# A change to a kernel

A Trainium2 kernel in raw Bass. Each change is traced through the code before it is run; then its result is given, and at the end why.

## The inputs

The reference program's inputs, by name, type and shape:

~~~text
x: float32 [64, 64, 256]
ctx_1024: float32 [64, 256, 256]
mask_BxS2_bf1: bool [64, 256]
L0_xattn_Wq: float32 [256, 256]
L0_xattn_bq: float32 [256]
L0_xattn_Wk: float32 [256, 256]
L0_xattn_bk: float32 [256]
L0_xattn_Wv: float32 [256, 256]
L0_xattn_bv: float32 [256]
L0_xattn_Wo: float32 [256, 256]
L0_xattn_bo: float32 [256]
L0_attn_w_qkv: float32 [256, 768]
L0_attn_proj_matrix: float32 [16, 16, 64]
L0_attn_w_out: float32 [256, 256]
L0_attn_b_out: float32 [256]
L0_ffn_ln1_w: float32 [256]
L0_ffn_c_attn_w: float32 [256, 768]
L0_ffn_c_proj_w: float32 [256, 256]
L0_ffn_ln2_w: float32 [256]
L0_ffn_router_w: float32 [256, 8]
L0_ffn_w1: float32 [256, 4096]
L0_ffn_w2: float32 [4096, 256]
~~~

## The kernel

This version passes the check below. Parts that the changes do not touch are left out, as marked.

~~~python
from contextlib import ExitStack
import concourse.bass as bass
from concourse import mybir
import numpy as np
F32 = mybir.dt.float32
U32 = mybir.dt.uint32
BF16 = mybir.dt.bfloat16
U8 = mybir.dt.uint8
ALU = mybir.AluOpType
ACT = mybir.ActivationFunctionType
AX = mybir.AxisListType
P = 128
B, SQ, D = 64, 64, 256
SK = 256
NH, HD = 16, 16
C = D // P
NP_ = NH // 2
FEAT = 64
E, FF = 8, 512
FB = FF // P
TILES = B * SQ // P
SLOTS = 2
ITERS = TILES // SLOTS
TOP = 2
ROWS = TOP * B * SQ
BLOCKS = ROWS // P + E
XW = D + 4
# ... lines 28 to 49 stand in the diff
             + ["var3", "xn3", "kB", "vB", "s3A", "m3A", "d3A", "s3B", "m3B", "d3B", "sumA", "sumB", "r3", "o3", "x3"]
             + ["var4", "xn4", "lg", "top", "ix", "ixf", "oh", "dl", "gate", "rk", "meta"])
POOL_STEPS = ["rs1", "xb1", "rs2", "xb2", "rs0", "rs3", "rs4", "sum", "copy", "sent"]
EPE_STEPS = ["xT", "up", "hT", "down"]
# ... lines 54 to 62 stand in the diff
             ("kpB", "dve", "kpB"), ("qpA", "dve", "qpA"), ("qpB", "dve", "qpB"), ("kvA", "act", "kv"),
             ("kvB", "dve", "kv"), ("aoA", "dve", "ao"), ("aoB", "dve", "ao"), ("aT2", "act", "aT2"),
             ("w2", "dve", "x2")]
# ... lines 66 to 71 stand in the diff
    def __init__(self, name, sems, steps):
# ... lines 73 to 75 left out
    def tick(self, u, name):
        assert self.steps[self.at[u] % len(self.steps)] == name, (name, self.steps[self.at[u] % len(self.steps)])
        self.at[u] += 1
        return self.sems[u], 1
    def done(self, u, name, i, bank=None):
        count = self.steps.index(name)
        if bank is not None and engine_that_reads(bank) == self.name:
            count = max(count, freed_at(bank, self.steps))
        return self.sems[u], i * len(self.steps) + self.credits[u] + count + 1
    def done_before(self, u, name, i):
        return self.sems[u], i * len(self.steps) + self.credits[u] - len(self.steps) + self.steps.index(name) + 1
# ... lines 87 to 93 left out
def build(nc, x, ctxT, mask, wq, bq, wk, bk, wv, bv, wo, bo, wqkv, proj, wout, bout, ln1, wattn, wproj, ln2,
          router, w1, w2, ident_d, hmask_d, causal_d, iota_d, before_d, earlier_d, row_d, dst_d, sorted_d, base_d, result_d, out):
    with ExitStack() as ctx:
        def sb(name, shape, dt=F32):
            return ctx.enter_context(nc.sbuf_tensor(name, shape, dt))
        def per_slot(name, shape, dt=F32):
            return [sb(f"{name}_{u}", shape, dt) for u in range(SLOTS)]
# ... lines 101 to 107 stand in the diff
        Wqkv, Wattn = (sb(n, [P, C, 3 * D]) for n in ("Wqkv", "Wattn"))
        Wout, Wproj = (sb(n, [P, C, D]) for n in ("Wout", "Wproj"))
        PB = sb("PB", [P, C, 8 * FEAT])
        Wr = sb("Wr", [P, C, E])
        before = sb("before", [P, P], BF16)
        ones_b = sb("ones_b", [P, P], BF16)
        earlier = sb("earlier", [P, E, E])
        W1 = sb("W1", [P, C, E * FF])
        W2 = sb("W2", [P, E * FB, D])
        bqT, bkT, bvT, ln1T, ln2T = (sb(n, [P, C]) for n in ("bqT", "bkT", "bvT", "ln1T", "ln2T"))
        bo_b, bout_b = (sb(n, [P, D]) for n in ("bo_b", "bout_b"))
        mhalf = sb("mhalf", [P, 1])
        x_in = per_slot("x_in", [P, D])
        ctxs = per_slot("ctxs", [P, C, 2, SK])
        mraw = per_slot("mraw", [P, 2, SK], U8)
        madd = per_slot("madd", [P, 2, SK])
# ... lines 124 to 130 left out
        qs = per_slot("qs", [P, C, P])
        qB = per_slot("qB", [P, 4, C, 2, 2, SQ])
        kT = per_slot("kT", [P, C, 2, SK])
# ... lines 134 to 141 stand in the diff
        at = xn
        qk = [pb[u][2][:, :, :].rearrange("p b (c t) -> p (b c) t", t=P) for u in range(SLOTS)]
        VW = NP_ * 34 + 30
        v2 = per_slot("v2", [P, 2, VW])
        kvb = per_slot("kvb", [P, 2, VW])
        kB = per_slot("kB", [P, C, 2, 8, SQ])
# ... lines 148 to 154 stand in the diff
        sc = [pb[u][0][:, 1, :] for u in range(SLOTS)]
        pos = per_slot("pos", [P, TOP], U32)
        dst = per_slot("dst", [P, TOP])
        used = sb("used", [P, E])
        first = sb("first", [P, E])
# ... lines 160 to 164 left out
        pbf = [[pb[u][r][:, :, :].rearrange("p a b -> p (a b)") for r in range(3)] for u in range(SLOTS)]
        ring = [[ctx.enter_context(nc.psum_tensor(f"ring{r}_{u}", [P, 512], F32)) for r in range(RING)]
# ... lines 167 to 175 left out
        ye = [(x_in[u], xres[u])[h] for u, h in VS]
        where = [sb(f"where_{v}", [P, 1], U32) for v in range(ESLOTS)]
        yd = [half_of(kT[u][:, :, :, :].rearrange("p a b c -> p (a b c)"), h, TOP * D) for u, h in VS]
# ... lines 179 to 185 stand in the diff
        block_loaded = [sem(f"block_loaded{v}") for v in range(ESLOTS)]
        result_sent = [sem(f"result_sent{v}") for v in range(ESLOTS)]
        tile_loaded = [sem(f"tile_loaded{v}") for v in range(ESLOTS)]
        first_added = [sem(f"first_added{v}") for v in range(ESLOTS)]
        second_added = [sem(f"second_added{v}") for v in range(ESLOTS)]
        out_stored = [sem(f"out_stored{v}") for v in range(ESLOTS)]
# ... lines 192 to 197 left out
        zeroed = sem("zeroed")
        ones_set = sem("ones_set")
        x_loaded = [sem(f"x_loaded{u}") for u in range(SLOTS)]
        ctx_loaded = [sem(f"ctx_loaded{u}") for u in range(SLOTS)]
        mask_loaded = [sem(f"mask_loaded{u}") for u in range(SLOTS)]
# ... lines 203 to 207 left out
        pe_ = Progress("pe", [sem(f"pe_steps{u}") for u in range(SLOTS)], PE_STEPS)
        act_ = Progress("act", [sem(f"act_steps{u}") for u in range(SLOTS)], ACT_STEPS)
        dve_ = Progress("dve", [sem(f"dve_steps{u}") for u in range(SLOTS)], DVE_STEPS)
        pool_ = Progress("pool", [sem(f"pool_steps{u}") for u in range(SLOTS)], POOL_STEPS)
        engine_of = {"act": act_, "dve": dve_}
        def bank(u, name):
            return ring[u][GROUP_AT[name] % RING]
        def reader_of(name):
            return engine_of[engine_that_reads(name)]
        def bank_free(u, name, i):
            engine = reader_of(name)
            return engine.sems[u], i * len(engine.steps) + engine.credits[u] + freed_at(name, engine.steps) + 1
        CHAIN = 10 + 21
        ITERS_WRITTEN = 2
        def in_turn(engine, half):
            half(0, 0, None, None)
            with engine.Fori(0, ITERS - 1) as i:
                half(1, i, 0, i)
                half(0, i + 1, 1, i)
# ... lines 227 to 286 stand in the diff
                for v in range(ESLOTS):
                    sp.wait_ge(*edve_.done_before(v, "y", i))
                    sp.sem_inc(sp_wait_taken, 1)
                    sp.dma_start(xs[v], sorted_d[bass.ds((i * ESLOTS + v) * P, P), :]).then_inc(block_loaded[v], 16)
            for v in range(ESLOTS):
                sp.wait_ge(*epool_.done(v, "sent", BLOCKS // ESLOTS - 1))
# ... lines 293 to 303 left out
        def _(pool):
# ... lines 305 to 319 left out
            for u in range(SLOTS):
                for b in range(2):
                    ones = v2[u][SQ * b:SQ * b + SQ, b, 0:NP_ * 34].rearrange("p (h w) -> p h w", w=17)[:, :, 16:17]
                    pool.memset(ones, 1.0).then_inc(zeroed, 1)
            for u in range(SLOTS):
# ... lines 325 to 331 stand in the diff
            def add_bias(u, i, n, src, bias):
                pool.tensor_tensor(xres[u][:, :], src[u][:, :], bias[:, :], ALU.add).then_inc(*pool_.tick(u, f"xb{n}"))
            def add_blocks(u, i):
                pool.tensor_tensor(xb[u][:, 0:D], xb[u][:, 0:D], xa[u][:, :], ALU.add).then_inc(*pool_.tick(u, "sum"))
# ... lines 336 to 349 left out
            def half(f, fi, s, si):
                def first(step, *args):
                    if f is not None:
                        step(f, fi, *args)
                def second(step, *args):
                    if s is not None:
                        step(s, si, *args)
# ... lines 357 to 362 left out
                first(rstd, 2)
# ... lines 364 to 369 stand in the diff
                    pool.wait_ge(*edve_.done(v, "y", i))
                    pool.sem_inc(pool_wait_taken, 1)
                    pool.indirect_dma_start(result_d, bass.IndirectOffsetOnAxis(ap=where[v][:, 0:1], axis=0), ye[v][:, :], None,
# ... lines 373 to 382 left out
        def _(pe):
            for u in range(SLOTS):
# ... lines 385 to 391 stand in the diff
                pe.wait_ge(*engine.done(u, step, i, bank=name))
                if reader_of(name) is not engine:
                    pe.wait_ge(*bank_free(u, name, i))
# ... lines 395 to 397 left out
            def features(u, name, col, w, w0, rhs, n):
                for c in range(C):
                    m = pe.matmul(bank(u, name)[:, col:col + n], w[:, c, w0:w0 + P], rhs(c),
                                  start=c == 0, stop=c == C - 1)
                return m
            def project_out(u, i, name, w, step, engine):
                pe.wait_ge(*engine.done(u, step, i, bank=name))
                if reader_of(name) is not engine:
                    pe.wait_ge(*bank_free(u, name, i))
# ... lines 407 to 428 stand in the diff
                pe.wait_ge(*act_.done(u, "xT1", i, bank="q1"))
                if reader_of("q1") is not act_:
                    pe.wait_ge(*bank_free(u, "q1", i))
# ... lines 432 to 578 left out
            def a_pair(u, i, p):
                if p + 2 < NP_:
                    a_scores(u, i, p + 2)
# ... lines 582 to 587 stand in the diff
                        step(f, fi, *args)
# ... lines 589 to 597 stand in the diff
                first(a_q)
# ... lines 599 to 614 left out
                second(c_pv)
# ... lines 616 to 622 stand in the diff
                second(d_route)
# ... lines 624 to 626 left out
            pe.wait_ge(experts_in, 32)
            with pe.Fori(0, BLOCKS // ESLOTS) as i:
# ... lines 629 to 664 left out
                e3 = e_up(3)
# ... lines 666 to 672 left out
        def _(act):
            for u in range(SLOTS):
                act.sem_inc(act_.sems[u], act_.credits[u])
                act.sem_inc(stored[u], 16)
# ... lines 677 to 683 stand in the diff
                src = bank(u, name)
                if scale is None:
                    a = act.activation(dst[:, :, :].rearrange("p c t -> p (c t)"), src[:, 0:C * P], ACT.Copy)
                else:
# ... lines 688 to 703 stand in the diff
                act.wait_ge(*pe_.done(u, "q1", i))
                for c in range(C):
                    a = act.activation(qs[u][:, c, :], bank(u, "q1")[:, c * P:(c + 1) * P], ACT.Identity,
                                       bias=bqT[:, c:c + 1])
                a.then_inc(*act_.tick(u, "q1"))
                act.wait_ge(*act_.done(u, "q1", i))
# ... lines 710 to 716 stand in the diff
            def b_out_t(u, i):
# ... lines 718 to 722 left out
            def d_x_t(u, i):
                copy_out(u, i, "xT4", xT[u], ln2T)
            def d_store(u, i):
                act.wait_ge(*dve_.done(u, "gate", i))
# ... lines 727 to 737 stand in the diff
                act.activation(pT[u][p % 2][:, :, :].rearrange("p a b -> p (a b)"), bank(u, f"pT{p}")[:, :],
                               ACT.Copy).then_inc(*act_.tick(u, f"pT{p}"))
# ... lines 740 to 750 left out
            def b_kv(u, i):
                act.wait_ge(*pe_.done(u, "kvA", i))
                src = bank(u, "kvA")[:, :].rearrange("p (j b w) -> p b j w", j=4, b=2)
                dst = kvb[u][:, :, 0:4 * 34].rearrange("p b (j w) -> p b j w", w=34)
# ... lines 755 to 758 left out
            def c_q(u, i):
                act.wait_ge(*pe_.done(u, "qk3", i))
                act.activation(qk[u][:, :, :].rearrange("p c t -> p (c t)"), bank(u, "qk3")[:, :],
                               ACT.Copy).then_inc(*act_.tick(u, "qk3"))
                act.wait_ge(*act_.done(u, "qk3", i))
# ... lines 764 to 775 stand in the diff
                    act.activation(pT[u][n][:, :, :].rearrange("p a b -> p (a b)"), bank(u, name)[:, :],
                                   ACT.Copy).then_inc(*act_.tick(u, name))
# ... lines 778 to 783 stand in the diff
                        step(f, fi, *args)
# ... lines 785 to 798 stand in the diff
                first(a_exp, 2)
# ... lines 800 to 812 left out
                first(a_exp, 7)
# ... lines 814 to 819 stand in the diff
                first(b_qk)
# ... lines 821 to 846 left out
        def _(dve):
            for u in range(SLOTS):
                dve.sem_inc(dve_.sems[u], dve_.credits[u])
                if u:
# ... lines 851 to 857 stand in the diff
            def link(u, i, ins):
                ins.then_inc(chain_links[u], 1)
                chained[u] += 1
                dve.wait_ge(chain_links[u], i * CHAIN + u * 3 * CHAIN + (chained[u] - 1) % CHAIN + 1)
# ... lines 862 to 867 left out
            def normalize(u, i, n, src, dst=xn):
                dve.wait_ge(*pool_.done(u, f"rs{n}", i))
                dve.tensor_scalar(dst[u][:, 0:D], src[:, 0:D], mv[u][:, 0:1], mv[u][:, 3:4], ALU.subtract,
                                  ALU.mult).then_inc(*dve_.tick(u, f"xn{n}"))
            def a_stats(u, i):
                dve.wait_ge(x_loaded[u], (i + 1) * 16)
                stats(u, i, 1, x_in[u])
# ... lines 875 to 888 stand in the diff
                dve.sem_inc(wait_taken, 1)
# ... lines 890 to 900 stand in the diff
                dve.wait_ge(*dve_.done(u, f"ri{p}", i))
# ... lines 902 to 937 left out
            def b_kv(u, i):
                dve.wait_ge(*pe_.done(u, "kvB", i))
                src = bank(u, "kvB")[:, :].rearrange("p (j b w) -> p b j w", j=4, b=2)
                dst = kvb[u][:, :, 4 * 34:8 * 34].rearrange("p b (j w) -> p b j w", w=34)
# ... lines 942 to 988 left out
            def c_keys(u, i):
                dve.wait_ge(*act_.done(u, "qk3", i))
# ... lines 991 to 997 stand in the diff
                src = bank(u, "v3")[:, :].rearrange("p (b j h d) -> p b j h d", b=2, j=NP_, h=2)
                dst = vB[u][:, :, 0:D].rearrange("p b (j h d) -> p b j h d", j=NP_, h=2)
# ... lines 1000 to 1003 left out
            def heads(ap):
                return ap.rearrange("p (h k) -> p h k", k=SQ)
            def c_max(u, i):
                for n, half in enumerate("AB"):
                    dve.wait_ge(*pe_.done(u, f"s3{half}", i))
                    dve.tensor_tensor(heads(pbf[u][n]), heads(bank(u, f"s3{half}")[:, :]),
# ... lines 1010 to 1020 stand in the diff
                    dve.wait_ge(*act_.done(u, f"e3{half}", i))
                    dve.tensor_reduce(su[u][:, 8 * n:8 * n + 8], heads(pbf[u][n]), AX.X,
                                      ALU.add).then_inc(*dve_.tick(u, f"sum{half}"))
                dve.wait_ge(*dve_.done(u, "sumB", i))
                dve.reciprocal(ri[u][:, :], su[u][:, :]).then_inc(*dve_.tick(u, "r3"))
# ... lines 1026 to 1038 left out
            def d_top(u, i):
                g = gt[u]
                dve.wait_ge(*pe_.done(u, "rt", i))
                dve.tensor_copy(g[:, 0:8], bank(u, "rt")[:, 0:E]).then_inc(*dve_.tick(u, "lg"))
                dve.wait_ge(*dve_.done(u, "lg", i))
                dve.sem_inc(wait_taken, 1)
                dve.max(g[:, 8:16], g[:, 0:8]).then_inc(*dve_.tick(u, "top"))
                dve.wait_ge(*dve_.done(u, "top", i))
                dve.sem_inc(wait_taken, 1)
                dve.max_index(gix[u][:, :], g[:, 8:16], g[:, 0:8]).then_inc(*dve_.tick(u, "ix"))
# ... lines 1049 to 1059 stand in the diff
                dve.wait_ge(*act_.done(u, "eg", i))
                link(u, i, dve.tensor_scalar(g[:, 33:34], g[:, 32:33], 1.0, None, ALU.add))
                link(u, i, dve.reciprocal(xb[u][:, D:D + 1], g[:, 33:34]))
                dve.tensor_tensor(xb[u][:, D + 1:D + 2], xb[u][:, D:D + 1], g[:, 32:33],
                                  ALU.mult).then_inc(*dve_.tick(u, "gate"))
            def d_place(u, i):
                s, r = sc[u], rk[u]
                end, over, over2, new, skip, ahead = (s[:, n * E:(n + 1) * E] for n in range(6))
                at_, hop = s[:, 48:64], s[:, 64:80]
# ... lines 1069 to 1071 left out
                dve.tensor_copy(r[:, :], bank(u, "rk")[:, 0:2 * TOP * E]).then_inc(*dve_.tick(u, "rk"))
# ... lines 1073 to 1087 left out
                dve.tensor_tensor(hop[:, 0:E], over, ahead, ALU.mult)
                link(u, i, dve.scalar_tensor_tensor(out=used[:, :], in0=new, scalar=-float(P), in1=end, op0=ALU.mult, op1=ALU.add))
                dve.tensor_reduce(hop[:, E:E + 1], new, AX.X, ALU.add)
# ... lines 1091 to 1097 stand in the diff
                dve.wait_ge(*pool_.done(u, "copy", i))
                for k in range(TOP):
                    last = xr[u][k][:, D:XW].bitcast(U32)
# ... lines 1101 to 1106 left out
            def half(f, fi, s, si):
                def first(step, *args):
                    if f is not None:
                        step(f, fi, *args)
                def second(step, *args):
                    if s is not None:
                        step(s, si, *args)
# ... lines 1114 to 1149 left out
                second(d_top)
# ... lines 1151 to 1156 stand in the diff
                def e_hT(v):
# ... lines 1158 to 1182 left out
_INS = ["x", "ctx_1024", "mask_BxS2_bf1", "L0_xattn_Wq", "L0_xattn_bq", "L0_xattn_Wk", "L0_xattn_bk", "L0_xattn_Wv",
# ... lines 1184 to 1186 left out
def kernel(**inputs):
    import concourse.bacc as bacc
    from concourse.bass_utils import run_bass_kernel_spmd
    arrays = {n: np.ascontiguousarray(inputs[n]) for n in _INS}
    arrays["x"] = arrays["x"].reshape(B * SQ, D)
# ... lines 1192 to 1199 stand in the diff
    empty = np.zeros((P, XW), np.uint32)
    empty[:, D + 1] = NOWHERE
    arrays["empty_row"] = empty.view(np.float32)
# ... lines 1203 to 1212 left out
~~~

## The check

Each version is built for the chip and then run in the instruction-level simulator with its race detector on. The run must end, and the outputs must be finite and agree with the reference within bounds. A version can fail by a data race, a semaphore race, a deadlock, NaN or inf, wrong values, a read of memory that it has not written, or a refusal by the build. The simulator fills memory that was never written with NaN and refuses most reads of bytes that still belong to an earlier tile.

## Change 1, to the kernel above

~~~diff
--- before.py
+++ after.py
@@ -28,22 +28,24 @@
 NOWHERE = 1 << 20
 ESLOTS = 4
 SCALE = float(HD) ** -0.5
+assert SCALE == 0.25
 EPS = 1e-5
-NEG = -3.4e38
+MASKED = 3.4e38
 RING = 3
-PE_STEPS = (["k1a", "k1b", "v1a", "v1b", "xT1", "q1", "s0", "s1"]
+NEXT = ["k1a", "k1b", "v1a", "v1b"]
+PE_STEPS = (["xT1", "q1", "s0", "s1"]
             + [n for p in range(NP_) for n in (([f"s{p + 2}"] if p + 2 < NP_ else []) + [f"pT{p}"] + ([f"pv{p - 1}"] if p else []))]
             + [f"pv{NP_ - 1}", "w1"]
             + ["xT2", "qk2", "v2", "kpA", "kpB", "qpA", "qpB", "kvA", "kvB", "aoA", "aoB", "aT2", "w2"]
             + ["xT3", "qk3", "v3", "s3A", "s3B", "pT3A", "pT3B", "o3A", "o3B", "aT3", "w3"]
-            + ["xT4", "rt", "rk"])
-ACT_STEPS = (["k1a", "k1b", "v1a", "v1b", "xT1", "q1", "qB", "exp0"] + [n for p in range(NP_) for n in (([f"exp{p + 1}"] if p + 1 < NP_ else []) + [f"pT{p}"])]
+            + NEXT + ["xT4", "rt", "rk"])
+ACT_STEPS = (["xT1", "q1", "qB", "exp0"] + [n for p in range(NP_) for n in (([f"exp{p + 1}"] if p + 1 < NP_ else []) + [f"pT{p}"])]
              + ["xT2", "qk2", "ekA", "ekB", "eqA", "eqB", "kv", "aT2"]
              + ["xT3", "qk3", "kB", "e3A", "e3B", "pT3A", "pT3B", "aT3"]
-             + ["xT4", "eg"])
-DVE_STEPS = (["var1", "xn1", "madd", "qB", "max0", "nb0", "max1", "nb1"]
+             + NEXT + ["xT4", "eg"])
+DVE_STEPS = (["var1", "xn1", "madd", "qB", "min0", "min1"]
              + [n for p in range(NP_) for n in ([f"ri{p}", f"nrm{p}"]
-                                                + ([f"max{p + 2}", f"nb{p + 2}"] if p + 2 < NP_ else []))]
+                                                + ([f"min{p + 2}"] if p + 2 < NP_ else []))]
              + ["o1a", "o1", "x1"]
              + ["var2", "xn2", "v2", "tkA", "kpA", "tkB", "kpB", "tqA", "qpA", "tqB", "qpB", "kv",
                 "den", "rden", "ao", "x2", "var0", "h0"]
@@ -54,9 +56,8 @@
 EACT_STEPS = ["xT", "gelu"]
 EDVE_STEPS = ["hT", "y"]
 EPOOL_STEPS = ["sent"]
-GROUPS = ([("k1a", "act", "k1a"), ("k1b", "act", "k1b"), ("v1a", "act", "v1a"), ("v1b", "act", "v1b"),
-           ("xT1", "act", "xT1"), ("q1", "act", "q1"), ("s0", "dve", "max0"), ("s1", "dve", "max1")]
-          + [n for p in range(NP_) for n in (([(f"s{p + 2}", "dve", f"max{p + 2}")] if p + 2 < NP_ else [])
+GROUPS = ([("xT1", "act", "xT1"), ("q1", "act", "q1"), ("s0", "dve", "min0"), ("s1", "dve", "min1")]
+          + [n for p in range(NP_) for n in (([(f"s{p + 2}", "dve", f"min{p + 2}")] if p + 2 < NP_ else [])
                                              + [(f"pT{p}", "act", f"pT{p}")])]
           + [("w1", "dve", "x1")]
           + [("xT2", "act", "xT2"), ("qk2", "act", "qk2"), ("v2", "dve", "v2"), ("kpA", "dve", "kpA"),
@@ -66,6 +67,7 @@
           + [("xT3", "act", "xT3"), ("qk3", "act", "qk3"), ("v3", "dve", "vB"), ("s3A", "dve", "s3A"),
              ("s3B", "dve", "s3B"), ("pT3A", "act", "pT3A"), ("pT3B", "act", "pT3B"), ("o3A", "dve", "o3"),
              ("o3B", "dve", "o3"), ("aT3", "act", "aT3"), ("w3", "dve", "x3")]
+          + [(name, "act", name) for name in NEXT]
           + [("xT4", "act", "xT4"), ("rt", "dve", "lg"), ("rk", "dve", "rk")])
 GROUP_AT = {name: n for n, (name, _, _) in enumerate(GROUPS)}
 class Progress:
@@ -101,7 +103,7 @@
         def sem(name):
             return ctx.enter_context(nc.semaphore(name))
         ident = sb("ident", [P, P])
-        hmask = sb("hmask", [P, 2])
+        hmask = sb("hmask", [P, 4])
         causal = sb("causal", [P, SQ])
         iota8 = sb("iota8", [P, E])
         Wq, Wk, Wv, Wo = (sb(n, [P, C, D]) for n in ("Wq", "Wk", "Wv", "Wo"))
@@ -134,8 +136,7 @@
         vS = per_slot("vS", [P, 2, 2, D])
         pb = [[sb(f"pb{r}_{u}", [P, 2, SK]) for r in range(3)] for u in range(SLOTS)]
         pT = [[sb(f"pT{r}_{u}", [P, 4, P]) for r in range(2)] for u in range(SLOTS)]
-        mx = per_slot("mx", [P, 2 * NP_])
-        nb = per_slot("nb", [P, 2 * NP_])
+        mn = per_slot("mn", [P, 2 * NP_])
         su = per_slot("su", [P, 2 * NP_])
         ri = per_slot("ri", [P, 2 * NP_])
         aT = qs
@@ -148,7 +149,6 @@
         vB = per_slot("vB", [P, 2, D + 32])
         gt = per_slot("gt", [P, 64])
         gix = per_slot("gix", [P, 8], U32)
-        oh = per_slot("oh", [P, TOP * E])
         ohb = per_slot("ohb", [P, TOP * E], BF16)
         rk = per_slot("rk", [P, 2 * TOP * E])
         cum8 = [pb[u][0][:, 0, 0:E * E].rearrange("p (a b) -> p a b", a=E) for u in range(SLOTS)]
@@ -179,7 +179,10 @@
         bd = [half_of(vS[u][:, :, :, :].rearrange("p a b c -> p (a b c)"), h, XW) for u, h in VS]
         banks = [b for u in range(SLOTS) for b in ring[u] + [psO[u]]]
         ebank = [banks[2 * v:2 * v + 2] for v in range(ESLOTS)]
+        first_weights_in = sem("first_weights_in")
         weights_in = sem("weights_in")
+        first_made = [sem(f"first_made{u}") for u in range(SLOTS)]
+        first_kept = [sem(f"first_kept{u}") for u in range(SLOTS)]
         experts_in = sem("experts_in")
         rows_cleared = sem("rows_cleared")
         rows_sent = [sem(f"rows_sent{u}") for u in range(SLOTS)]
@@ -227,60 +230,65 @@
             half(1, ITERS - 1, 0, ITERS - 1)
             half(None, None, 1, ITERS - 1)
         block = ctx.enter_context(nc.Block())
-        loads = [
-            (ident[:, :], ident_d), (hmask[:, :], hmask_d), (causal[:, :], causal_d),
-            (iota8[:, :], iota_d), (before[:, :], before_d), (earlier[:, :, :], earlier_d),
-            *((dst[u][:, :], dst_d[u]) for u in range(SLOTS)),
-            (Wq[:, :, :], wq.rearrange("(c p) n -> p c n", p=P)),
-            (bqT[:, :], bq.rearrange("(c p) -> p c", p=P)),
+        first_loads = [
+            (ident[:, :], ident_d),
             (Wk[:, :, :], wk.rearrange("(c p) n -> p c n", p=P)),
             (bkT[:, :], bk.rearrange("(c p) -> p c", p=P)),
             (Wv[:, :, :], wv.rearrange("(c p) n -> p c n", p=P)),
+            (bo_b[:, :], bo.rearrange("(o n) -> o n", o=1).to_broadcast([P, D])),
+            (Wq[:, :, :], wq.rearrange("(c p) n -> p c n", p=P)),
+            (bqT[:, :], bq.rearrange("(c p) -> p c", p=P)),
+            (hmask[:, :], hmask_d),
             (bvT[:, :], bv.rearrange("(c p) -> p c", p=P)),
-            (bo_b[:, :], bo.rearrange("(o n) -> o n", o=1).to_broadcast([P, D])),
+            (bout_b[:, :], bout.rearrange("(o n) -> o n", o=1).to_broadcast([P, D])),
+        ]
+        loads = [
             (Wo[:, :, :], wo.rearrange("(c p) n -> p c n", p=P)),
             (Wqkv[:, :, :], wqkv.rearrange("(c p) n -> p c n", p=P)),
             (Wout[:, :, :], wout.rearrange("(c p) n -> p c n", p=P)),
-            (bout_b[:, :], bout.rearrange("(o n) -> o n", o=1).to_broadcast([P, D])),
             (ln1T[:, :], ln1.rearrange("(c p) -> p c", p=P)),
             (Wattn[:, :, :], wattn.rearrange("(c p) n -> p c n", p=P)),
             (Wproj[:, :, :], wproj.rearrange("(c p) n -> p c n", p=P)),
+            (causal[:, :], causal_d), (iota8[:, :], iota_d), (before[:, :], before_d), (earlier[:, :, :], earlier_d),
+            *((dst[u][:, :], dst_d[u]) for u in range(SLOTS)),
             (ln2T[:, :], ln2.rearrange("(c p) -> p c", p=P)),
             (Wr[:, :, :], router.rearrange("(c p) n -> p c n", p=P)),
         ]
+        NF = len(first_loads)
         NW = len(loads) + NH
         @block.sync
         def _(sp):
             with nc.allow_non_contiguous_dma(reason="biases laid along partitions, once"):
-                for dst, src in loads:
-                    sp.dma_start(dst, src).then_inc(weights_in, 16)
-            sp.wait_ge(zeroed, 1)
-            for h in range(NH):
-                r = HD * (h % 8)
-                sp.dma_start(PB[r:r + HD, h // 8, FEAT * (h % 8):FEAT * (h % 8) + FEAT], proj[h]).then_inc(weights_in, 16)
-            sp.wait_ge(weights_in, 16 * NW)
-            sp.dma_start(sorted_d.rearrange("(s p) n -> s p n", p=P),
-                         row_d.unsqueeze(0).to_broadcast([BLOCKS, P, XW])).then_inc(rows_cleared, 16)
-            sp.dma_start(W1[:, :, :], w1.rearrange("(c p) n -> p c n", p=P)).then_inc(experts_in, 16)
-            sp.dma_start(W2[:, :, :], w2.rearrange("(f p) n -> p f n", p=P)).then_inc(experts_in, 16)
-            with sp.Fori(0, ITERS) as i:
+                for dst_, src in first_loads:
+                    sp.dma_start(dst_, src).then_inc(first_weights_in, 16)
+            def load_x(u, t):
+                sp.dma_start(x_in[u][:, :], x[bass.ds((t * SLOTS + u) * P, P), :]).then_inc(x_loaded[u], 16)
+            def load_mask(u, t):
+                sp.dma_start(mraw[u][:, :, :], mask[bass.ds((t * SLOTS + u) * 2, 2), :].rearrange("(o b) k -> o b k", o=1)
+                             .to_broadcast([P, 2, SK])).then_inc(mask_loaded[u], 16)
+            def load_context(u, t):
+                for b in range(2):
+                    sp.dma_start(ctxs[u][:, :, b, :], ctxT[bass.ds(((t * SLOTS + u) * 2 + b) * D, D), :]
+                                 .rearrange("(c p) k -> p c k", p=P)).then_inc(ctx_loaded[u], 16)
+            for u in range(SLOTS):
+                load_context(u, 0)
+                load_x(u, 0)
+                load_mask(u, 0)
+            for u in range(SLOTS):
+                sp.wait_ge(first_made[u], len(NEXT))
+            with sp.Fori(0, ITERS - 1) as i:
                 for u in range(SLOTS):
-                    sp.wait_ge(*dve_.done_before(u, "xn1", i))
+                    sp.wait_ge(*dve_.done(u, "xn1", i))
                     sp.sem_inc(sp_wait_taken, 1)
-                    sp.wait_ge(*pool_.done_before(u, "xb1", i))
+                    sp.wait_ge(*pool_.done(u, "xb1", i))
                     sp.sem_inc(sp_wait_taken, 1)
-                    sp.dma_start(x_in[u][:, :], x[bass.ds((i * SLOTS + u) * P, P), :]).then_inc(x_loaded[u], 16)
-                    sp.wait_ge(*dve_.done_before(u, "madd", i))
+                    load_x(u, i + 1)
+                    sp.wait_ge(*dve_.done(u, "madd", i))
                     sp.sem_inc(sp_wait_taken, 1)
-                    sp.dma_start(mraw[u][:, :, :],
-                                 mask[bass.ds((i * SLOTS + u) * 2, 2), :].rearrange("(o b) k -> o b k", o=1)
-                                 .to_broadcast([P, 2, SK])).then_inc(mask_loaded[u], 16)
+                    load_mask(u, i + 1)
                     sp.wait_ge(*pe_.done_before(u, "v1b", i))
                     sp.sem_inc(sp_wait_taken, 1)
-                    for b in range(2):
-                        sp.dma_start(ctxs[u][:, :, b, :],
-                                     ctxT[bass.ds(((i * SLOTS + u) * 2 + b) * D, D), :]
-                                     .rearrange("(c p) k -> p c k", p=P)).then_inc(ctx_loaded[u], 16)
+                    load_context(u, i + 1)
             for u in range(SLOTS):
                 sp.wait_ge(*pool_.done(u, "sent", ITERS - 1))
             with sp.Fori(0, BLOCKS // ESLOTS) as i:
@@ -325,7 +333,7 @@
                 pool.sem_inc(pool_.sems[u], pool_.credits[u])
             for v in range(ESLOTS):
                 pool.sem_inc(epool_.sems[v], epool_.credits[v])
-            pool.wait_ge(weights_in, 16 * NW)
+            pool.wait_ge(first_weights_in, 16 * NF)
             def rstd(u, i, n):
                 pool.wait_ge(*dve_.done(u, f"var{n}", i))
                 pool.tensor_tensor(mv[u][:, 3:4], mv[u][:, 2:3], mhalf[:, :], ALU.pow).then_inc(*pool_.tick(u, f"rs{n}"))
@@ -364,6 +372,8 @@
                 first(add_bias, 2, xa, bout_b)
                 second(copy_rows)
                 second(sort_rows)
+                if s is None:
+                    pool.wait_ge(weights_in, 16 * NW)
             in_turn(pool, half)
             with pool.Fori(0, BLOCKS // ESLOTS) as i:
                 def send(v):
@@ -385,7 +395,7 @@
                 pe.sem_inc(pe_.sems[u], pe_.credits[u])
             for v in range(ESLOTS):
                 pe.sem_inc(epe_.sems[v], epe_.credits[v])
-            pe.wait_ge(weights_in, 16 * NW)
+            pe.wait_ge(first_weights_in, 16 * NF)
             pe.wait_ge(state_set, SLOTS + 4)
             pe.wait_ge(zeroed, 1 + 4 * SLOTS + 2 * SLOTS)
             def transpose_x(u, i, name, source, step, engine=dve_):
@@ -407,22 +417,26 @@
                 for c in range(C):
                     m = pe.matmul(bank(u, name)[:, 0:D], aT[u][:, c, :], w[:, c, :], start=c == 0, stop=c == C - 1)
                 m.then_inc(*pe_.tick(u, name))
-            def a_keys(u, i):
-                pe.wait_ge(ctx_loaded[u], (i + 1) * 32)
-                for c2, name in enumerate(("k1a", "k1b")):
-                    pe.wait_ge(*bank_free(u, name, i))
-                    m = features(u, name, 0, Wk, c2 * P,
-                                 lambda c: ctxs[u][:, c, :, :].rearrange("p b k -> p (b k)"), 2 * SK)
-                    m.then_inc(*pe_.tick(u, name))
-            def a_values(u, i):
-                for b, name in enumerate(("v1a", "v1b")):
-                    pe.wait_ge(*bank_free(u, name, i))
-                    for kh in range(2):
-                        for c in range(C):
-                            m = pe.matmul(bank(u, name)[:, kh * D:(kh + 1) * D],
-                                          ctxs[u][:, c, b, kh * P:(kh + 1) * P], Wv[:, c, :],
-                                          start=c == 0, stop=c == C - 1)
-                    m.then_inc(*pe_.tick(u, name))
+            def project_context(u, n, psum):
+                if n < C:
+                    for c in range(C):
+                        m = pe.matmul(psum[:, :], Wk[:, c, n * P:(n + 1) * P], ctxs[u][:, c, :, :].rearrange("p b k -> p (b k)"),
+                                      start=c == 0, stop=c == C - 1)
+                    return m
+                for kh in range(2):
+                    for c in range(C):
+                        m = pe.matmul(psum[:, kh * D:(kh + 1) * D], ctxs[u][:, c, n - C, kh * P:(kh + 1) * P], Wv[:, c, :],
+                                      start=c == 0, stop=c == C - 1)
+                return m
+            def next_context(u, i, *parts):
+                if isinstance(i, int) and i == ITERS - 1:
+                    for n in parts:
+                        pe.sem_inc(*pe_.tick(u, NEXT[n]))
+                    return
+                pe.wait_ge(ctx_loaded[u], (i + 2) * 32)
+                for n in parts:
+                    pe.wait_ge(*bank_free(u, NEXT[n], i))
+                    project_context(u, n, bank(u, NEXT[n])).then_inc(*pe_.tick(u, NEXT[n]))
             def a_x_t(u, i):
                 transpose_x(u, i, "xT1", xn[u], "xn1")
             def a_q(u, i):
@@ -582,6 +596,14 @@
                 a_probs_t(u, i, p)
                 if p:
                     a_pv(u, i, p - 1)
+            for u in range(SLOTS):
+                pe.wait_ge(ctx_loaded[u], 32)
+                for n in range(len(NEXT)):
+                    if n >= RING:
+                        pe.wait_ge(first_kept[u], n - RING + 1)
+                    project_context(u, n, ring[u][n % RING]).then_inc(first_made[u], 1)
+            for u in range(SLOTS):
+                pe.wait_ge(first_kept[u], len(NEXT))
             def half(f, fi, s, si):
                 def first(step, *args):
                     if f is not None:
@@ -589,9 +611,7 @@
                 def second(step, *args):
                     if s is not None:
                         step(s, si, *args)
-                first(a_keys)
                 second(b_keys)
-                first(a_values)
                 second(b_queries)
                 first(a_x_t)
                 second(b_kv)
@@ -616,7 +636,11 @@
                 second(c_out_t)
                 first(a_pair, 7)
                 second(c_project)
+                second(next_context, 0, 1)
+                second(next_context, 2, 3)
                 first(a_pv, 7)
+                if s is None:
+                    pe.wait_ge(weights_in, 16 * NW)
                 first(a_project)
                 second(d_x_t)
                 first(b_x_t)
@@ -677,7 +701,14 @@
             for v in range(ESLOTS):
                 act.sem_inc(eact_.sems[v], eact_.credits[v])
                 act.sem_inc(out_stored[v], 16)
-            act.wait_ge(weights_in, 16 * NW)
+            with nc.allow_non_contiguous_dma(reason="layer norms' weights laid along partitions, once"):
+                for dst_, src in loads:
+                    act.dma_start(dst_, src).then_inc(weights_in, 16)
+            act.wait_ge(zeroed, 1)
+            for h in range(NH):
+                r = HD * (h % 8)
+                act.dma_start(PB[r:r + HD, h // 8, FEAT * (h % 8):FEAT * (h % 8) + FEAT], proj[h]).then_inc(weights_in, 16)
+            act.wait_ge(first_weights_in, 16 * NF)
             act.wait_ge(zeroed, 1 + 4 * SLOTS + 2 * SLOTS)
             def copy_out(u, i, name, dst, scale=None):
                 act.wait_ge(*pe_.done(u, name, i))
@@ -688,16 +719,19 @@
                     for c in range(C):
                         a = act.activation(dst[:, c, :], src[:, c * P:(c + 1) * P], ACT.Copy, scale=scale[:, c:c + 1])
                 a.then_inc(*act_.tick(u, name))
-            def a_keys(u, i):
-                for c, name in enumerate(("k1a", "k1b")):
-                    act.wait_ge(*pe_.done(u, name, i))
-                    act.activation(kT[u][:, c, :, :].rearrange("p b k -> p (b k)"), bank(u, name)[:, :], ACT.Identity,
-                                   bias=bkT[:, c:c + 1]).then_inc(*act_.tick(u, name))
-            def a_values(u, i):
-                for b, name in enumerate(("v1a", "v1b")):
-                    act.wait_ge(*pe_.done(u, name, i))
-                    act.activation(vS[u][:, b, :, :].rearrange("p k n -> p (k n)"), bank(u, name)[:, :],
-                                   ACT.Copy).then_inc(*act_.tick(u, name))
+            def keep_context(u, n, psum):
+                if n < C:
+                    return act.activation(kT[u][:, n, :, :].rearrange("p b k -> p (b k)"), psum[:, :], ACT.Identity,
+                                          bias=bkT[:, n:n + 1])
+                return act.activation(vS[u][:, n - C, :, :].rearrange("p k n -> p (k n)"), psum[:, :], ACT.Copy)
+            def next_context(u, i, *parts):
+                if isinstance(i, int) and i == ITERS - 1:
+                    for n in parts:
+                        act.sem_inc(*act_.tick(u, NEXT[n]))
+                    return
+                for n in parts:
+                    act.wait_ge(*pe_.done(u, NEXT[n], i))
+                    keep_context(u, n, bank(u, NEXT[n])).then_inc(*act_.tick(u, NEXT[n]))
             def a_x_t(u, i):
                 copy_out(u, i, "xT1", xT[u])
             def a_q(u, i):
@@ -710,7 +744,7 @@
                 for j in range(4):
                     r = slice(32 * j, 32 * j + 32)
                     a = act.activation(qB[u][r, j, :, :, 1, :].rearrange("p c b q -> p (c b) q"),
-                                       qs[u][r, :, :].rearrange("p c (b q) -> p (c b) q", b=2), ACT.Copy, scale=hmask[r, 1:2])
+                                       qs[u][r, :, :].rearrange("p c (b q) -> p (c b) q", b=2), ACT.Copy, scale=hmask[r, 3:4])
                 a.then_inc(*act_.tick(u, "qB"))
             def b_x_t(u, i):
                 copy_out(u, i, "xT2", xT[u])
@@ -727,11 +761,11 @@
                 act.wait_ge(*pool_.done(u, "sum", i))
                 act.dma_start(base_d[bass.ds((i * SLOTS + u) * P, P), :], xb[u][:, :]).then_inc(stored[u], 16)
             def a_exp(u, i, p):
-                act.wait_ge(*dve_.done(u, f"nb{p}", i))
+                act.wait_ge(*dve_.done(u, f"min{p}", i))
                 for b in range(2):
                     n = 2 * p + b
-                    a = act.activation(pb[u][p % 3][:, b, :], pb[u][p % 3][:, b, :], ACT.Exp, bias=nb[u][:, n:n + 1],
-                                       scale=SCALE, accum_out=su[u][:, n:n + 1])
+                    a = act.activation(pb[u][p % 3][:, b, :], pb[u][p % 3][:, b, :], ACT.Exp, bias=mn[u][:, n:n + 1],
+                                       scale=-1.0, accum_out=su[u][:, n:n + 1])
                 a.then_inc(*act_.tick(u, f"exp{p}"))
             def a_pt(u, i, p):
                 act.wait_ge(*pe_.done(u, f"pT{p}", i))
@@ -764,12 +798,12 @@
                 for j in range(4):
                     r = slice(32 * j, 32 * j + 32)
                     a = act.activation(kB[u][r, :, :, 2 * j + 1, :].rearrange("p c b k -> p (c b) k"),
-                                       qk[u][r, C:2 * C, :].rearrange("p c (b k) -> p (c b) k", b=2), ACT.Copy, scale=hmask[r, 1:2])
+                                       qk[u][r, C:2 * C, :].rearrange("p c (b k) -> p (c b) k", b=2), ACT.Copy, scale=hmask[r, 3:4])
                 a.then_inc(*act_.tick(u, "kB"))
             def c_exp(u, i):
                 for n, half in enumerate("AB"):
                     act.wait_ge(*dve_.done(u, f"d3{half}", i))
-                    act.activation(pbf[u][n], pbf[u][n], ACT.Exp, scale=SCALE).then_inc(*act_.tick(u, f"e3{half}"))
+                    act.activation(pbf[u][n], pbf[u][n], ACT.Exp, scale=-1.0).then_inc(*act_.tick(u, f"e3{half}"))
             def c_pt(u, i):
                 for n, name in enumerate(("pT3A", "pT3B")):
                     act.wait_ge(*pe_.done(u, name, i))
@@ -778,6 +812,10 @@
             def d_gate(u, i):
                 act.wait_ge(*dve_.done(u, "dl", i))
                 act.activation(gt[u][:, 32:33], gt[u][:, 24:25], ACT.Exp).then_inc(*act_.tick(u, "eg"))
+            for u in range(SLOTS):
+                for n in range(len(NEXT)):
+                    act.wait_ge(first_made[u], n + 1)
+                    keep_context(u, n, ring[u][n % RING]).then_inc(first_kept[u], 1)
             def half(f, fi, s, si):
                 def first(step, *args):
                     if f is not None:
@@ -785,14 +823,18 @@
                 def second(step, *args):
                     if s is not None:
                         step(s, si, *args)
-                first(a_keys)
                 second(b_exp, "k")
-                first(a_values)
                 second(b_exp, "q")
                 first(a_x_t)
                 second(b_kv)
                 first(a_q)
                 first(a_exp, 0)
+                if s is None:
+                    act.wait_ge(weights_in, 16 * NW)
+                    act.dma_start(sorted_d.rearrange("(s p) n -> s p n", p=P),
+                                  row_d.unsqueeze(0).to_broadcast([BLOCKS, P, XW])).then_inc(rows_cleared, 16)
+                    act.dma_start(W1[:, :, :], w1.rearrange("(c p) n -> p c n", p=P)).then_inc(experts_in, 16)
+                    act.dma_start(W2[:, :, :], w2.rearrange("(f p) n -> p f n", p=P)).then_inc(experts_in, 16)
                 second(b_out_t)
                 first(a_exp, 1)
                 first(a_pt, 0)
@@ -814,6 +856,8 @@
                 first(a_pt, 6)
                 second(c_out_t)
                 first(a_pt, 7)
+                second(next_context, 0, 1)
+                second(next_context, 2, 3)
                 second(d_x_t)
                 first(b_x_t)
                 second(d_gate)
@@ -851,7 +895,7 @@
                     dve.sem_inc(chain_links[u], u * 3 * CHAIN)
             for v in range(ESLOTS):
                 dve.sem_inc(edve_.sems[v], edve_.credits[v])
-            dve.wait_ge(weights_in, 16 * NW)
+            dve.wait_ge(first_weights_in, 16 * NF)
             dve.wait_ge(state_set, SLOTS + 4)
             dve.wait_ge(zeroed, 1 + 4 * SLOTS + 2 * SLOTS)
             chained = [0] * SLOTS
@@ -875,14 +919,14 @@
             def a_norm(u, i):
                 normalize(u, i, 1, x_in[u])
                 dve.wait_ge(mask_loaded[u], (i + 1) * 16)
-                dve.tensor_scalar(madd[u][:, :, :], mraw[u][:, :, :], -NEG, NEG, ALU.mult,
+                dve.tensor_scalar(madd[u][:, :, :], mraw[u][:, :, :], -MASKED, MASKED, ALU.mult,
                                   ALU.add).then_inc(*dve_.tick(u, "madd"))
             def a_query(u, i):
                 dve.wait_ge(*act_.done(u, "q1", i))
                 for j in range(4):
                     r = slice(32 * j, 32 * j + 32)
                     t = dve.tensor_scalar(qB[u][r, j, :, :, 0, :].rearrange("p c b q -> p (c b) q"),
-                                          qs[u][r, :, :].rearrange("p c (b q) -> p (c b) q", b=2), hmask[r, 0:1], None, ALU.mult)
+                                          qs[u][r, :, :].rearrange("p c (b q) -> p (c b) q", b=2), hmask[r, 2:3], None, ALU.mult)
                 t.then_inc(*dve_.tick(u, "qB"))
             def a_max(u, i, p):
                 dve.wait_ge(*pe_.done(u, f"s{p}", i))
@@ -890,11 +934,8 @@
                 for b in range(2):
                     n = 2 * p + b
                     t = dve.tensor_tensor_reduce(pb[u][p % 3][:, b, :], bank(u, f"s{p}")[:, b * SK:(b + 1) * SK],
-                                                 madd[u][:, b, :], 1.0, NEG, ALU.add, ALU.max, mx[u][:, n:n + 1])
-                t.then_inc(*dve_.tick(u, f"max{p}"))
-                dve.wait_ge(*dve_.done(u, f"max{p}", i))
-                dve.tensor_scalar(nb[u][:, 2 * p:2 * p + 2], mx[u][:, 2 * p:2 * p + 2], -SCALE, None,
-                                  ALU.mult).then_inc(*dve_.tick(u, f"nb{p}"))
+                                                 madd[u][:, b, :], 1.0, MASKED, ALU.add, ALU.min, mn[u][:, n:n + 1])
+                t.then_inc(*dve_.tick(u, f"min{p}"))
             def a_divide(u, i, p):
                 dve.wait_ge(*act_.done(u, f"exp{p}", i))
                 dve.reciprocal(ri[u][:, 2 * p:2 * p + 2], su[u][:, 2 * p:2 * p + 2]).then_inc(*dve_.tick(u, f"ri{p}"))
@@ -991,7 +1032,7 @@
                 for j in range(4):
                     r = slice(32 * j, 32 * j + 32)
                     t = dve.tensor_scalar(kB[u][r, :, :, 2 * j, :].rearrange("p c b k -> p (c b) k"),
-                                          qk[u][r, C:2 * C, :].rearrange("p c (b k) -> p (c b) k", b=2), hmask[r, 0:1], None, ALU.mult)
+                                          qk[u][r, C:2 * C, :].rearrange("p c (b k) -> p (c b) k", b=2), hmask[r, 2:3], None, ALU.mult)
                 t.then_inc(*dve_.tick(u, "kB"))
             def c_value(u, i):
                 dve.wait_ge(*pe_.done(u, "v3", i))
@@ -1010,11 +1051,11 @@
                                       causal[:, :].unsqueeze(1).to_broadcast([P, 8, SQ]),
                                       ALU.add).then_inc(*dve_.tick(u, f"s3{half}"))
                     dve.wait_ge(*dve_.done(u, f"s3{half}", i))
-                    dve.tensor_reduce(mx[u][:, 8 * n:8 * n + 8], heads(pbf[u][n]), AX.X,
-                                      ALU.max).then_inc(*dve_.tick(u, f"m3{half}"))
+                    dve.tensor_reduce(mn[u][:, 8 * n:8 * n + 8], heads(pbf[u][n]), AX.X,
+                                      ALU.min).then_inc(*dve_.tick(u, f"m3{half}"))
                     dve.wait_ge(*dve_.done(u, f"m3{half}", i))
                     dve.tensor_tensor(heads(pbf[u][n]), heads(pbf[u][n]),
-                                      mx[u][:, 8 * n:8 * n + 8].unsqueeze(2).to_broadcast([P, 8, SQ]),
+                                      mn[u][:, 8 * n:8 * n + 8].unsqueeze(2).to_broadcast([P, 8, SQ]),
                                       ALU.subtract).then_inc(*dve_.tick(u, f"d3{half}"))
             def c_sum(u, i):
                 for n, half in enumerate("AB"):
@@ -1049,11 +1090,8 @@
                 dve.wait_ge(*dve_.done(u, "ix", i))
                 dve.tensor_copy(g[:, 16:24], gix[u][:, :]).then_inc(*dve_.tick(u, "ixf"))
                 dve.wait_ge(*dve_.done(u, "ixf", i))
-                for k in range(TOP):
-                    dve.tensor_scalar(oh[u][:, k * E:(k + 1) * E], iota8[:, :], g[:, 16 + k:17 + k], None, ALU.is_equal)
-                for k in range(TOP):
-                    t = dve.tensor_scalar(ohb[u][:, k * E:(k + 1) * E], iota8[:, :], g[:, 16 + k:17 + k], None, ALU.is_equal)
-                t.then_inc(*dve_.tick(u, "oh"))
+                dve.tensor_tensor(ohb[u][:, :].rearrange("p (k e) -> p k e", k=TOP), iota8[:, :].unsqueeze(1).to_broadcast([P, TOP, E]),
+                                  g[:, 16:18].unsqueeze(2).to_broadcast([P, TOP, E]), ALU.is_equal).then_inc(*dve_.tick(u, "oh"))
                 dve.tensor_tensor(g[:, 24:25], g[:, 9:10], g[:, 8:9], ALU.subtract).then_inc(*dve_.tick(u, "dl"))
             def d_gate(u, i):
                 g = gt[u]
@@ -1091,7 +1129,7 @@
                 link(u, i, dve.scalar_tensor_tensor(out=first[:, :], in0=new, scalar=float(P), in1=first[:, :], op0=ALU.mult, op1=ALU.add))
                 link(u, i, dve.tensor_tensor(first[:, :], first[:, :], hop[:, 0:E], ALU.add))
                 link(u, i, dve.scalar_tensor_tensor(out=unused[:, :], in0=hop[:, E:E + 1], scalar=float(P), in1=unused[:, :], op0=ALU.mult, op1=ALU.add))
-                link(u, i, dve.tensor_tensor(at_, at_, oh[u][:, :], ALU.mult))
+                link(u, i, dve.tensor_tensor(at_, at_, ohb[u][:, :], ALU.mult))
                 link(u, i, dve.tensor_reduce(gt[u][:, 40:42], both_(at_), AX.X, ALU.add))
                 dve.wait_ge(*pool_.done_before(u, "sent", i))
                 dve.tensor_copy(pos[u][:, :], gt[u][:, 40:42])
@@ -1151,6 +1189,8 @@
                 second(d_gate)
                 first(b_value)
                 second(d_place)
+                if s is None:
+                    dve.wait_ge(weights_in, 16 * NW)
             in_turn(dve, half)
             assert chained == [CHAIN * ITERS_WRITTEN] * SLOTS, chained
             with dve.Fori(0, BLOCKS // ESLOTS) as i:
@@ -1192,8 +1232,9 @@
     arrays["ctx_1024"] = np.ascontiguousarray(arrays["ctx_1024"].transpose(0, 2, 1)).reshape(B * D, SK)
     q = np.arange(P) % SQ
     arrays["ident"] = np.eye(P, dtype=np.float32)
-    arrays["hmask"] = (np.arange(P)[:, None] // HD % 2 == np.arange(2)[None, :]).astype(np.float32)
-    arrays["causal"] = np.where(np.arange(SQ)[None, :] > q[:, None], NEG, 0.0).astype(np.float32)
+    parity = (np.arange(P)[:, None] // HD % 2 == np.arange(2)[None, :]).astype(np.float32)
+    arrays["hmask"] = np.concatenate([parity, np.where(parity > 0, -SCALE, 0.0).astype(np.float32)], axis=1)
+    arrays["causal"] = np.where(np.arange(SQ)[None, :] > q[:, None], MASKED, 0.0).astype(np.float32)
     arrays["iota8"] = np.tile(np.arange(E, dtype=np.float32), (P, 1))
     arrays["before"] = np.triu(np.ones((P, P), np.float32), 1).astype(mybir.dt.np(BF16))
     arrays["earlier"] = np.broadcast_to(np.tril(np.ones((E, E), np.float32), -1), (P, E, E)).copy()
~~~

### Trace

1. Hunks in the diff's order.
- Constants: `NEG` becomes `MASKED`; the four context steps move into `NEXT`, after `w3` in `PE_STEPS`, after `aT3` in `ACT_STEPS`; `max`/`nb` become `min` in `DVE_STEPS`. `GROUPS` follows.
- Buffers: `hmask` is 4 wide; `mn` replaces `mx` and `nb`; `oh` goes.
- Semaphores: `first_weights_in`, `first_made`, `first_kept`.
- Sync: `first_loads` plus trip-0 data, then a loop of `ITERS - 1` trips prefetching `i + 1`.
- Pool: start wait changed, late `weights_in` wait.
- PE: `project_context`, `next_context`, a prologue on `ring[u][n % RING]`, late `weights_in` wait.
- ACT: issues `loads`, `PB`, the `sorted_d` clear, W1 and W2; adds `keep_context`, `next_context` and a prologue; `scale=-1.0`; `hmask[r, 3:4]`.
- DVE: minima, `hmask[r, 2:3]`, a single one-hot into `ohb`, late wait.
- Host: the `hmask` and `causal` contents.

2. Are the signs right? The query holds -0.25 times q, so PSUM holds the negated scaled score. `madd` is 0 where the mask is 1 and 3.4e38 where it is 0. Adding a moderate score stays below the fp32 maximum, so the sum is finite. The minimum m enters as bias with scale -1: exp(m - x), at most 1, and 0 where masked. In block 3, `subtract` leaves x - m, then `scale=-1.0`. The host line `np.where(parity > 0, -SCALE, 0.0)` puts the factor in columns 2 and 3. Values agree.

3. Does merging `mx` and `nb` into `mn` add a hazard? ACT reads `mn[u]` as the bias of `a_exp`; `c_max` writes it later, after `pe_.done(u, "s3A", i)`. That matmul depends on all eight probabilities of the slot, hence on all eight exponentials. The next trip's minima follow the `d3A` and `d3B` reads through waits: `c_exp` on ACT waits for those steps, and `c_sum` on DVE waits for `e3A` and `e3B`. No overlap.

4. One-hot: `iota8` viewed [P,2,8] against `g[:, 16:18]` viewed [P,2,8], output `ohb` viewed [P,2,8]. Zero and one are exact in bf16, and `at_ * ohb` is a legal SBUF pair. `t` is no longer needed for the tick. Uses of `oh` in omitted lines cannot be seen.

5. Are weights present before use? The trip-0 first half uses `ident`, Wk, Wv, Wq, their biases, `hmask`, `bo_b` and `bout_b`, all in `first_loads`. PE waits `weights_in` before `first(a_project)` (Wo). ACT waits after `a_exp` 0, before its scaled copies. DVE and Pool wait at the end of that half, before any `second`. `PB` still follows `zeroed` 1. Each wait asks for the full count, as the Trainium skill requires for DMA completion.

6. Context counts. The prologue loads trip 0: `ctx_loaded` 32. Sync trip 0 follows `first_made` 4, so `ctxs` of trip 0 has been read; it loads trip 1, giving 64. PE trip 0 waits (0+2)*32 = 64. Sync trip 1 waits `done_before(v1b, 1)`, the projection of trip 1, then loads trip 2: 96, and PE trip 1 waits 96. The loop's last trip i = ITERS-2 loads ITERS-1, and the last PE trip takes the skip. x and mask reach (i+1)*16 likewise.

7. Prologue banks: n = 0,1,2 on rings 0,1,2; n = 3 reuses ring 0 after `first_kept` 1, which is ACT's read of n = 0. PE then waits for 4, so the banks are free and `kT`, `vS` hold data. In later trips the new context is projected on PE after all score matmuls of that slot. `a_pv` 7 that follows in the half belongs to the other slot. So `kT`/`vS` are not overwritten early.

8. Could the new position deadlock? `GROUPS` counts 18 through `pT7`, `w1` at 18, `xT2` at 19 to `w2` at 31, `xT3` at 32 to `w3` at 42, `k1a` at 43 to `v1b` at 46. `v1a` is 45, ring 0, last used by `w3` (42), read by `x3`. PE therefore needs DVE's `x3` of the second slot before `a_pv` 7 of the first. If DVE took the first slot's `o1` before that `x3`, both would stop. The DVE half's order (lines 1114 to 1149) is left out, so this stays open and is not charged.

9. Now the skip on the last trip. `in_turn` ends with `half(1, ITERS - 1, 0, ITERS - 1)` and `half(None, None, 1, ITERS - 1)`; si is a Python int there, so the branch is taken:
`pe.sem_inc(*pe_.tick(u, NEXT[n]))`.
The line before is `second(c_project)`, whose last matmul carries `.then_inc(*pe_.tick(u, name))` for `w3` on the same `pe_.sems[u]`. Nothing waits between them. Does the bare increment follow the matmul's completion? The Trainium skill's PSUM page says it does not: semaphore operations run on the sequencer, which waits only for earlier instructions to be dispatched.

10. Numbers: let `w3` bring slot 0's semaphore from K to K+1. The four bare increments can fire while the matmul is in flight, giving K+4. DVE's `x3` needs at least K+1 for `pe_.done(u, "w3", i)`, so an increment named `k1a` can meet it with `w3` unfinished. DVE would then read a bank that TensorE still writes.

11. Is ACT alike? In the closing half f is None, so `second(c_out_t)` ticks `aT3` by an activation and `act.sem_inc(*act_.tick(u, NEXT[n]))` comes next, with no `a_pt` 7 between. PE's `c_project` waits for `aT3` and can be released by the bare increment while `aT` is being written. Earlier bare increments on these semaphores are the credits, issued before any engine instruction, so they do not have this order problem; those on `wait_taken` and `pool_wait_taken` are on other semaphores.

12. Weighing. Arithmetic, loads, counts and prologue agree. The fault expected first is that the `w3` and `aT3` waits can be met by different increments, those of the matmul or activation and those of the sequencer. The detector would report this as a semaphore race. The hidden DVE order (a deadlock) ranks second, and a detector that treats the increments as in order with the engine would let the version pass. The forecast is a semaphore race, held with moderate confidence.

Verdict before the run: it fails with a semaphore race (chance of passing: 42 in 100).

### Result

The version failed with a semaphore race.

~~~text
SemaphoreRace: DVE (I-4360) waits for semaphore $168 pe_steps0 >= 979, which can be met by PE (I-1725) (incremented it to 978), PE (I-1739) (incremented it to 979) and also by PE (I-1725) (incremented it to 978), PE (I-1740) (incremented it to 980): on hardware the wait may pass after either.
~~~

## Trying a fix

Steps 9 and 10 found this fault. On the last trip `w3` brings `pe_steps0` to 15*58 + 58 + 51 = 979, taking a credit of 58; I-1740, the bare `k1a` increment that the message puts at 980, can meet DVE's wait first. Step 11's `aT3` slip on ACT is mended too.

~~~diff
--- before.py
+++ after.py
@@ -431,4 +431,5 @@
             def next_context(u, i, *parts):
                 if isinstance(i, int) and i == ITERS - 1:
+                    pe.wait_ge(*pe_.done(u, "w3", i))
                     for n in parts:
                         pe.sem_inc(*pe_.tick(u, NEXT[n]))
@@ -727,4 +728,5 @@
             def next_context(u, i, *parts):
                 if isinstance(i, int) and i == ITERS - 1:
+                    act.wait_ge(*act_.done(u, "aT3", i))
                     for n in parts:
                         act.sem_inc(*act_.tick(u, NEXT[n]))
~~~

Each bare increment now comes after the completion of `w3` or `aT3`, so it is ordered after every increment that the waits on them count. The second call repeats a wait already met, which is harmless. The engine waits only for work it has already issued, so no circular wait arises, and no count changes. The remaining risk is a second fault behind this one in the last trip or the expert stage, whose lines are partly left out. Chance of passing: 84 in 100.

The patched version passed the check.

The pass confirms that waiting for `w3` and `aT3` before the bare increments cures the fault; the patched version was not run on a chip. No run tested the PE hunk without the ACT hunk, so the ACT hunk is not proven needed. "taking a credit of 58" rests on a left-out line, though the numbers fit it. On the last trip PE and ACT give up issuing later work before `w3` and `aT3` complete; the prefetch stays.

## Why change 1 failed

The rule is the one that step 9 takes from the Trainium skill's PSUM page: an increment by the sequencer, with no wait or drain between, tells nothing of an engine instruction dispatched before it. The same rule makes a chip liable to harm: DVE could read the bank while TensorE writes it, giving wrong data or a collision error (not run). Before the change the four context steps were matmuls on every trip, which complete in program order, and no bare increment stood behind `w3`.

The trace in hindsight. The forecast was right, by the true cause. Step 5 is false in one phrase: ACT waits "before its scaled copies". The `qB` copies scaled by `hmask[r, 3:4]` come before `exp0` in `ACT_STEPS`, hence before that wait; they are safe because `hmask` is in `first_loads`.

Step 8 rested on left-out DVE lines. The patched version leaves that order alone and passes, so the deadlock does not occur in the simulator.

Step 11's second place, on ACT, is not named by the message; the patched version orders it as well. Step 12's doubt about the detector is settled for PE: it does not order a bare increment behind a matmul's.

To carry over. When a bare semaphore increment lands on a counter that engine instructions also raise, check each `wait_ge` that does not count it: it is enough that the bare increment is ordered after that wait, or after the increments that the wait counts. A wait by the engine for its own preceding step, as here, gives the second order. With neither order, and with increments of 1 like these, the wait can be met by the bare increment.
